# Graph network edge and node update followed by product-key expert lookup

A Trainium2 kernel in raw Bass, and a series of changes to it. Each change is traced through the code, then its result is given.

The first block normalizes node tiles of R rows, transposes them and stores the products `P_d` and `Q_d`, while vector marks edges whose destination occurs earlier in the same edge tile. `edges` then runs one of two variants, chosen by `shared`: it gathers rows of `P_d` and `Q_d`, applies two layers and scatter-adds into the two `agg_d` tables. The last block updates each node from its aggregate and looks up `PICKS` expert rows per node. Within a block the five engine streams run on rotating slots ordered only by semaphores. Between blocks, waits that close or open a stream order most of the DMAs that the next block relies on.

## The inputs

The reference program's inputs, by name, type and shape:

~~~text
x: float32 [1250, 512]
src: int32 [21250]
dst: int32 [21250]
edge_attr_64: float32 [21250, 64]
L0_gnn_W1: float32 [1088, 512]
L0_gnn_b1: float32 [512]
L0_gnn_W2: float32 [512, 512]
L0_gnn_b2: float32 [512]
L0_gnn_W3: float32 [1024, 512]
L0_gnn_b3: float32 [512]
L0_gnn_W4: float32 [512, 512]
L0_gnn_b4: float32 [512]
L0_gnn_gamma: float32 [512]
L0_gnn_beta: float32 [512]
L0_ffn_Wq: float32 [512, 1024]
L0_ffn_bq: float32 [1024]
L0_ffn_keys: float32 [8, 2, 256, 64]
L0_ffn_w_down: float32 [65536, 512]
L0_ffn_w_up: float32 [65536, 512]
~~~

## The kernel

This version passes the check below. Parts that the changes do not touch are left out, as marked.

~~~python
import concourse.bass as bass
from concourse import mybir
from contextlib import ExitStack
def gnn_peer_kernel(nc, x, src_cols, dst_cols, dst_row, ea_t, W1, b1, W2, b2, W3, b3, W4, b4,
                    gamma, beta, Wq, bq_cols, keys_t, w_du, out):
    f32 = mybir.dt.float32
    i32, u32 = mybir.dt.int32, mybir.dt.uint32
    ALU = mybir.AluOpType
    ACT = mybir.ActivationFunctionType
    AX = mybir.AxisListType.X
    NODES, D = x.shape
    EC, EDGES = ea_t.shape
    R = src_cols.shape[0]
    NT = NODES // R
    ET = EDGES // R
    KC = D // 128
    HEADS, TOPK = 8, 8
    HALF = keys_t.shape[0] // 2
    NKEYS = keys_t.shape[1] // HEADS
    PICKS = HEADS * TOPK
    CPT = ET // NT
    EPS = 1e-5
    LN2 = 0.6931471805599453
    ACT_TABLES = "natural_log_exp_and_others"
    UMAX = 1e9
    WIDE = 33546
    DSLOTS = 8
    RING = 24
    assert NT * R == NODES and ET * R == EDGES and CPT * NT == ET and NT % 2 == 0
    ctx = ExitStack()
    with ctx:
        def sb(name, shape, dt=f32):
            return ctx.enter_context(nc.sbuf_tensor(name, shape, dt))
        def sem(name):
            return ctx.enter_context(nc.semaphore(name))
        def sems(name, n):
            return [sem(f"{name}{k}") for k in range(n)]
        def static(i):
            return isinstance(i, int)
        def need(eng, s, value):
            if not isinstance(value, int) or value > 0:
                eng.wait_ge(s, value)
# ... lines 43 to 46 left out
        P_d = nc.dram_tensor("P_d", (NODES, D), f32, kind="Internal").ap()
        Q_d = nc.dram_tensor("Q_d", (NODES, D), f32, kind="Internal").ap()
        xn_d = nc.dram_tensor("xn_d", (NODES, D), f32, kind="Internal").ap()
        agg_d = [nc.dram_tensor(f"agg{k}_d", (NODES + R, D), f32, kind="Internal").ap() for k in range(2)]
# ... lines 51 to 76 left out
        banks = [ctx.enter_context(nc.psum_tensor(f"bank{k}", [128, 512], f32)) for k in range(8)]
        w3a, w4 = w1a[:, 0:KC, :], w1a[:, KC:2 * KC, :]
        def carve(at, rows, *dims):
            n = 1
            for d in dims:
                n *= d
            v = wide[0:rows, at:at + n]
            if len(dims) == 2:
                v = v.rearrange("p (a b) -> p a b", a=dims[0])
            elif len(dims) == 3:
                v = v.rearrange("p (a b c) -> p a b c", a=dims[0], b=dims[1])
            return v, at + n
        c_in, c_w1, c_cst, c_cst2 = sem("c_in"), sem("c_w1"), sem("c_cst"), sem("c_cst2")
        passed = sem("passed")
        c_idx, c_wlate = sem("c_idx"), sem("c_wlate")
        n_x, n_row = sems("n_x", 2), sems("n_row", 2)
        n_stat, n_mv, n_lv, n_rs, n_xn = (sem(n) for n in ("n_stat", "n_mv", "n_lv", "n_rs", "n_xn"))
        n_T, n_xt, n_mm, n_ev, n_evp = (sem(n) for n in ("n_T", "n_xt", "n_mm", "n_ev", "n_evp"))
        n_dc, n_dup, n_dd, n_m, n_sx = (sem(n) for n in ("n_dc", "n_dup", "n_dd", "n_m", "n_sx"))
        n_cs, n_any, n_sh = sem("n_cs"), sem("n_any"), sem("n_sh")
        n_st, n_sto, n_zero = sems("n_st", 2), sems("n_sto", 2), sem("n_zero")
        at = 0
        xt, at = carve(at, R, 2, D)
        xn, at = carve(at, R, 2, D)
        xnT, at = carve(at, 128, 2, KC, 128)
# ... lines 102 to 112 left out
        assert at <= WIDE
        def in_range(c, i, lo=0, hi=ET):
            return not static(i) or lo <= c < hi
        def rows_of(table, t):
            return table[bass.ds(t * R, R), :]
        with nc.Block() as block:
            @block.sync
            def _(sp):
                def load_x(c, i):
                    need(sp, n_xn, c + 2 * i - 1)
                    sp.dma_start(xt[:, c % 2, :], rows_of(x, c + 2 * i)).then_inc(n_x[c % 2], 16)
                def load_row(c, i):
                    need(sp, n_dup, (c + 2 * i - 1) * CPT)
                    sp.dma_start(rows0[:, c % 2, :],
                                 dst_row[0:1, bass.ds((c + 2 * i) * (CPT * R), CPT * R)]
                                 .to_broadcast([128, CPT * R])).then_inc(n_row[c % 2], 16)
                load_x(0, 0)
                for m in range(2):
                    sp.dma_start(w1a[:, m * KC:(m + 1) * KC, :],
                                 W1[m * D:(m + 1) * D, :].rearrange("(k p) n -> p k n", p=128)).then_inc(c_w1, 16)
                    if m == 0:
                        load_x(1, 0)
                for dst_, src_ in ((srcc, src_cols), (dsti, dst_cols)):
                    sp.dma_start(dst_[:, :], src_).then_inc(c_idx, 16)
                load_row(0, 0)
                load_row(1, 0)
                def step(c, i):
                    if not static(i):
                        load_x(c, i)
                        load_row(c, i)
                    t = c - 2
                    if t >= 0:
                        sp.wait_ge(n_ev, t + 2 * i + 1)
                        sp.wait_ge(n_evp, t + 2 * i + 1)
                        for k, table in enumerate((P_d, Q_d)):
                            sp.dma_start(rows_of(table, t + 2 * i), pq[:, t % 2, k, :]).then_inc(n_st[t % 2], 16)
                with sp.Fori(0, (NT - 2) // 2) as i:
                    step(2, i)
                    step(3, i)
                step(NT, 0)
                step(NT + 1, 0)
                for k in range(2):
                    sp.wait_ge(n_st[k], 32 * (NT // 2))
            @block.gpsimd
            def _(pool):
                pool.memset(ident[:, :], 0.0).then_inc(c_cst, 1)
                pool.memset(before[:, :], 1.0).then_inc(c_cst, 1)
                pool.wait_ge(c_cst, 2)
                pool.affine_select(out=ident[:, :], in_=ident[:, :], compare_op=ALU.not_equal, fill=1.0,
                                   base=0, pattern=[[-1, 128]], channel_multiplier=1).then_inc(c_cst, 1)
                pool.affine_select(out=before[:, :], in_=before[:, :], compare_op=ALU.is_gt, fill=0.0,
                                   base=0, pattern=[[-1, 128]], channel_multiplier=1).then_inc(c_cst, 1)
                pool.iota(dummy[:, :], [[0, 1]], base=NODES, channel_multiplier=1,
                          allow_small_or_imprecise_dtypes=True).then_inc(c_cst, 1)
                pool.iota(iota8[:, :], [[1, TOPK]], base=0, channel_multiplier=0,
                          allow_small_or_imprecise_dtypes=True).then_inc(c_cst, 1)
                pool.memset(eps[:, :], EPS).then_inc(c_cst, 1)
                pool.memset(ln2[:, :], LN2).then_inc(c_cst, 1)
                pool.memset(zero[:, :], 0.0).then_inc(c_cst, 1)
                pool.memset(ones[:, :], 1.0).then_inc(c_cst, 1)
            @block.scalar
            def _(act):
                act.preload_act_table_set(ACT_TABLES)
                row = lambda v: v.rearrange("(a n) -> a n", a=1).to_broadcast([128, D])
                act.wait_ge(c_cst, 10)
                act.dma_start(b1b, row(b1)).then_inc(c_in, 16)
                for a in agg_d:
                    act.dma_start(a[NODES:NODES + R, :], zero[:, :]).then_inc(n_zero, 16)
                def step(c, i):
                    if c < NT or not static(i):
                        s = c % 2
                        act.wait_ge(n_mv, c + 2 * i + 1)
                        act.activation(lv[:, s, 0:1], mv[:, s, 1:2], ACT.Ln, bias=eps[0:R, :]).then_inc(n_lv, 1)
                        act.wait_ge(n_lv, c + 2 * i + 1)
                        act.activation(lv[:, s, 1:2], lv[:, s, 0:1], ACT.Exp, scale=-0.5).then_inc(n_rs, 1)
                    t = c - 2
                    if t >= 0:
                        act.wait_ge(n_mm, t + 2 * i + 1)
                        need(act, n_st[t % 2], 32 * (t // 2 + i))
                        act.activation(pq[:, t % 2, 0, :], banks[2 + 2 * (t % 2)][0:R, :], ACT.Copy).then_inc(n_evp, 1)
                    if c < NT or not static(i):
                        act.wait_ge(n_T, c + 2 * i + 1)
                        need(act, n_mm, c + 2 * i - 1)
                        act.activation(xnT[:, c % 2, :, 0:R],
                                       banks[c % 2][:, :].rearrange("p (k r) -> p k r", k=KC)[:, :, 0:R],
                                       ACT.Copy).then_inc(n_xt, 1)
                        act.wait_ge(n_xn, c + 2 * i + 1)
                        act.dma_start(rows_of(xn_d, c + 2 * i), xn[:, c % 2, :]).then_inc(n_sto[c % 2], 16)
                        for a in agg_d:
                            act.dma_start(rows_of(a, c + 2 * i), zero[:, :]).then_inc(n_zero, 16)
                step(0, 0)
                step(1, 0)
                with act.Fori(0, (NT - 2) // 2) as i:
                    step(2, i)
                    step(3, i)
                step(NT, 0)
                act.dma_start(w1c[:, :], W1[2 * D:2 * D + EC, :]).then_inc(c_cst2, 16)
                act.dma_start(b2b, row(b2)).then_inc(c_cst2, 16)
                act.dma_start(w2[:, :, :], W2.rearrange("(k p) n -> p k n", p=128)).then_inc(c_cst2, 16)
                step(NT + 1, 0)
                act.wait_ge(n_zero, 16 * 2 * (NT + 1))
                act.wait_ge(n_sto[0], 16 * NT // 2)
                act.wait_ge(n_sto[1], 16 * NT // 2)
            @block.vector
            def _(dve):
                dve.wait_ge(c_cst, 10)
                def step(c, i):
                    n, s = c + 2 * i, c % 2
                    if c < NT or not static(i):
                        dve.wait_ge(n_x[s], 16 * (c // 2 + i + 1))
                        dve.bn_stats(st[:, s, :], xt[:, s, :]).then_inc(n_stat, 1)
                        wait_alone(dve, n_stat, n + 1)
                        dve.bn_aggr(mv[:, s, :], st[:, s, :]).then_inc(n_mv, 1)
                    t = c - 2
                    if t >= 0:
                        if t == 0:
                            dve.wait_ge(c_in, 16)
                        dve.wait_ge(n_mm, t + 2 * i + 1)
                        need(dve, n_st[t % 2], 32 * (t // 2 + i))
                        dve.tensor_tensor(pq[:, t % 2, 1, :], banks[3 + 2 * (t % 2)][0:R, :], b1b[0:R, :],
                                          ALU.add).then_inc(n_ev, 1)
                    if c < NT or not static(i):
                        dve.wait_ge(n_rs, n + 1)
                        need(dve, n_T, n - 1)
                        need(dve, n_sto[s], 16 * (c // 2 + i))
                        dve.tensor_scalar(xn[:, s, :], xt[:, s, :], mv[:, s, 0:1], lv[:, s, 1:2],
                                          ALU.subtract, ALU.mult).then_inc(n_xn, 1)
                    if c == 1:
                        dve.wait_ge(c_idx, 32)
                        dve.tensor_copy(dstf[:, :], dsti[:, :]).then_inc(n_sx, 1)
                        dve.wait_ge(n_sx, 1)
                    if in_range(c - 1, i, 0, NT):
                        m, t = n - 1, c - 1
                        dve.wait_ge(n_sx, m + 1)
                        dve.tensor_copy(dc[:, :], dstf[:, bass.ds(m * CPT, CPT)]).then_inc(n_dc, 1)
                        dve.wait_ge(n_dc, m + 1)
                        dve.wait_ge(n_row[t % 2], 16 * (t // 2 + i + 1))
                        for k in range(CPT):
                            need(dve, n_dup, m * CPT + k - 3)
                            dve.scalar_tensor_tensor(
                                hit[:, k % 4, :], rows0[0:R, t % 2, k * R:(k + 1) * R], dc[:, k:k + 1],
                                before[0:R, 0:R], ALU.is_equal, ALU.mult,
                                accum_out=cnt[:, bass.ds(m * CPT + k, 1)]).then_inc(n_dup, 1)
                        dve.tensor_scalar(dd[:, :], dc[:, :], -1.0, dummy[:, 0:1], ALU.mult, ALU.add).then_inc(n_dd, 1)
                        dve.wait_ge(n_dup, (m + 1) * CPT)
                        dve.wait_ge(n_dd, m + 1)
                        dve.scalar_tensor_tensor(mm[:, :], cnt[:, bass.ds(m * CPT, CPT)], 0.0, dd[:, :],
                                                 ALU.is_gt, ALU.mult).then_inc(n_m, 1)
                        dve.wait_ge(n_m, m + 1)
                        dve.tensor_tensor(sidx[:, bass.ds(m * CPT, CPT)], mm[:, :], dc[:, :], ALU.add).then_inc(n_sx, 1)
                step(0, 0)
                step(1, 0)
                with dve.Fori(0, (NT - 2) // 2) as i:
                    step(2, i)
                    step(3, i)
                step(NT, 0)
                dve.wait_ge(n_dup, ET)
                dve.tensor_reduce(cnts[:, :], cnt[:, :], AX, ALU.add).then_inc(n_cs, 1)
                step(NT + 1, 0)
                dve.wait_ge(n_any, 1)
                dve.tensor_scalar(shared[:, :], banks[0][0:1, 0:1], 1.0, None, ALU.min).then_inc(n_sh, 1)
                dve.wait_ge(n_sh, 1)
            @block.tensor
            def _(pe):
                pe.wait_ge(c_cst, 10)
                def step(c, i):
                    if c < NT or not static(i):
                        n = c + 2 * i
                        pe.wait_ge(n_xn, n + 1)
                        need(pe, n_xt, n - 1)
                        for k in range(KC):
                            last = pe.transpose(banks[c % 2][:, 128 * k:128 * k + R],
                                                xn[:, c % 2, 128 * k:128 * (k + 1)], ident[0:R, 0:R])
                        last.then_inc(n_T, 1)
                    t = c - 1
                    if t >= 0:
                        pe.wait_ge(n_xt, t + 2 * i + 1)
                        need(pe, n_ev, t + 2 * i - 1)
                        need(pe, n_evp, t + 2 * i - 1)
                        for m in range(2):
                            for k in range(KC):
                                last = pe.matmul(banks[2 + 2 * (t % 2) + m][0:R, :], xnT[:, t % 2, k, 0:R],
                                                 w1a[:, m * KC + k, :],
                                                 start=(k == 0), stop=(k == KC - 1))
                        last.then_inc(n_mm, 1)
                step(0, 0)
                pe.wait_ge(c_w1, 32)
                step(1, 0)
                with pe.Fori(0, (NT - 2) // 2) as i:
                    step(2, i)
                    step(3, i)
                step(NT, 0)
                pe.wait_ge(n_cs, 1)
                pe.wait_ge(n_xt, NT)
                pe.matmul(banks[0][:, 0:1], ones[:, :], cnts[:, :], start=True, stop=True).then_inc(n_any, 1)
        LAG = 4
        PASSES = ET + LAG
        FIRST, LAST = 12, ET - 2
# ... lines 311 to 340 left out
        def run(eng, step, first=0, last=ET + 9):
            for n in range(first, FIRST):
                step(n, 0)
            with eng.Fori(0, (LAST - FIRST) // 4) as i:
                for c in range(FIRST, FIRST + 4):
                    step(c, i)
            for n in range(LAST, last):
                step(n, 0)
        def edges(plain):
            HS = 4 if plain else 2
            with nc.Block() as block:
                @block.sync
                def _(sp):
                    def load(g, j):
                        if g < ET // 2:
                            need(sp, e_E, 2 * (g + 2 * j) - 2)
                            sp.dma_start(ea[:, g % 2, :], ea_t[:, bass.ds((g + 2 * j) * (2 * R), 2 * R)])\
                              .then_inc(e_ea[g % 2], 16)
                        q = -1 if plain else g - 3
                        if q >= 0:
                            need(sp, e_sel, 2 * (q + 2 * j) - 2)
                            sp.dma_start(rowb[:, q % 2, :],
                                         dst_row[0:1, bass.ds((q + 2 * j) * (2 * R), 2 * R)].to_broadcast([128, 2 * R]))\
                              .then_inc(e_row[q % 2], 16)
                    for g in range(5):
                        load(g, 0)
                    for dst_, src_ in ((w3x[:, :, :], W3[0:D, :]), (w3a, W3[D:2 * D, :]), (w4, W4), (wq[:, :, :], Wq)):
                        sp.dma_start(dst_, src_.rearrange("(k p) n -> p k n", p=128)).then_inc(c_wlate, 16)
                    sp.dma_start(keys[:, :], keys_t).then_inc(c_wlate, 16)
                    sp.dma_start(bqc[:, :], bq_cols).then_inc(c_wlate, 16)
                    for dst_, v in ((b3b, b3), (b4b, b4), (gab, gamma), (beb, beta)):
                        sp.dma_start(dst_[:, :], v.rearrange("(a n) -> a n", a=1).to_broadcast([128, D]))\
                          .then_inc(c_wlate, 16)
                    with sp.Fori(0, (ET // 2 - 5) // 2) as j:
                        load(5, j)
                        load(6, j)
                    for g in range(ET // 2, ET // 2 + 3):
                        load(g, 0)
                @block.gpsimd
                def _(pool):
                    def step(c, i):
                        if in_range(c + 2, i):
                            t, k = c + 2, (c + 2) % 4
                            need(pool, e_gat[k], 32 * (t // 4 + i))
                            wait_alone(pool, e_pre, t + 4 * i - 3)
                            pool.tensor_copy(gix[:, k, 0:1], srcc[:, bass.ds(t + 4 * i, 1)]).then_inc(e_ix, 1)
                            pool.tensor_copy(gix[:, k, 1:2], dsti[:, bass.ds(t + 4 * i, 1)]).then_inc(e_ix, 1)
                            wait_alone(pool, e_ix, 2 * (t + 4 * i) + 2)
                            for m, table in enumerate((P_d, Q_d)):
                                pool.indirect_dma_start(
                                    out=G[:, k, m, :], out_offset=None, in_=table,
                                    in_offset=bass.IndirectOffsetOnAxis(ap=gix[:, k, m:m + 1], axis=0),
                                    bounds_check=NODES - 1, oob_is_err=True).then_inc(e_gat[k], 16)
                        back = 8 if plain else 9
                        if in_range(c - back, i):
                            t, k = c - back, (c - back) % 4
                            wait_alone(pool, e_sc[t % 2], 16 * (t // 2 + 2 * i))
                            pool.tensor_copy(six[:, k, :], sidx[:, bass.ds(t + 4 * i, 1)]).then_inc(e_sci, 1)
                            pool.wait_ge(e_sci, t + 4 * i + 1)
                            if plain:
                                wait_alone(pool, e_h, t + 4 * i + LAG + 1)
                            else:
                                wait_alone(pool, e_ms, t + 4 * i + 1)
                            pool.indirect_dma_start(
                                out=agg_d[t % 2], out_offset=bass.IndirectOffsetOnAxis(ap=six[:, k, :], axis=0),
                                in_=H[:, k, D:2 * D] if plain else msum[:, k, :], in_offset=None,
                                bounds_check=NODES + R - 1, oob_is_err=True, compute_op=ALU.add)\
                                .then_inc(e_sc[t % 2], 16)
                    run(pool, step, first=-2)
                    for k in range(2):
                        pool.wait_ge(e_sc[k], 16 * (ET // 2))
                @block.scalar
                def _(act):
                    act.preload_act_table_set(ACT_TABLES)
                    def step(c, i):
                        n = c + 4 * i
                        if in_range(c - 3, i, 0, PASSES):
                            p = c - 3
                            lo, hi = span(p, i)
                            v = V[:, p % 2, lo:hi]
                            act.wait_ge(e_v, n - 2)
                            act.activation(v, v, ACT.Ln, bias=1.0).then_inc(e_ln, 1)
                        if in_range(c - 2, i, 0, PASSES):
                            p = c - 2
                            lo, hi = span(p, i)
                            if in_range(p, i):
                                act.wait_ge(e_pre, n - 1)
                            if in_range(p - LAG, i):
                                act.wait_ge(e_x2, n - 1 - LAG)
                            act.activation(U[:, p % 2, lo:hi], X[:, p % 4, lo:hi], ACT.Exp).then_inc(e_u, 1)
                        if in_range(c - 3, i, 0, PASSES):
                            act.wait_ge(e_ln, n - 2)
                            act.activation(v, v, ACT.Exp, bias=ln2[0:R, :], scale=-1.0).then_inc(e_r, 1)
                        if in_range(c - 2, i, 0, PASSES):
                            p = c - 2
                            lo, hi = span(p, i)
                            act.wait_ge(e_c, n - 1)
                            need(act, e_h, n - 3)
                            act.activation(V[:, p % 2, lo:hi], U[:, p % 2, lo:hi], ACT.Square).then_inc(e_v, 1)
                        if in_range(c - 4, i):
                            t = c - 4
                            act.wait_ge(e_T, n - 3)
                            need(act, e_W2, n - 5)
                            act.activation(hT[:, t % 2, :, 0:R],
                                           Tb[t % 2][:, :].rearrange("p (k r) -> p k r", k=KC)[:, :, 0:R],
                                           ACT.Copy).then_inc(e_hT, 1)
                        if not plain and in_range(c - 8, i):
                            t = c - 8
                            act.wait_ge(e_S, n - 7)
                            need(act, e_sc[t % 2], 16 * ((t - 4) // 2 + 2 * i + 1))
                            act.activation(msum[:, t % 4, :], Sb[t % 2][0:R, :], ACT.Copy).then_inc(e_ms, 1)
                    run(act, step)
                @block.vector
                def _(dve):
                    def step(c, i):
                        n = c + 4 * i
                        if in_range(c - 6, i):
                            t = c - 6
                            dve.wait_ge(e_W2, n - 5)
                            dve.tensor_tensor(X[:, (t + LAG) % 4, D:2 * D], Wb[t % 2][0:R, :], b2b[0:R, :],
                                              ALU.add).then_inc(e_x2, 1)
                        if in_range(c - 1, i):
                            t = c - 1
                            k = t % 4
                            dve.wait_ge(e_E, n)
                            dve.wait_ge(e_gat[k], 32 * (t // 4 + i + 1))
                            dve.tensor_tensor(X[:, k, 0:D], Eb[t % 2][0:R, :], G[:, k, 0, :], ALU.add).then_inc(e_a1, 1)
                            dve.wait_ge(e_a1, n)
                            dve.tensor_tensor(X[:, k, 0:D], X[:, k, 0:D], G[:, k, 1, :], ALU.add).then_inc(e_pre, 1)
                        if not plain and in_range(c - 7, i):
                            t = c - 7
                            dve.wait_ge(e_row[(t // 2) % 2], 16 * (t // 4 + i + 1))
                            dve.tensor_copy(dcol[:, t % 2, :], dstf[:, bass.ds(t + 4 * i, 1)]).then_inc(e_dcol, 1)
                            dve.wait_ge(e_dcol, n - 6)
                            need(dve, e_S, n - 8)
                            dve.tensor_scalar(sel[:, t % 2, :], rowb[0:R, (t // 2) % 2, (t % 2) * R:(t % 2 + 1) * R],
                                              dcol[:, t % 2, :], None, ALU.is_equal).then_inc(e_sel, 1)
                        if in_range(c - 2, i, 0, PASSES):
                            p = c - 2
                            lo, hi = span(p, i)
                            u = U[:, p % 2, lo:hi]
                            dve.wait_ge(e_u, n - 1)
                            dve.tensor_scalar(u, u, UMAX, 1.0, ALU.min, ALU.add).then_inc(e_c, 1)
                        if in_range(c - 3, i, 0, PASSES):
                            p = c - 3
                            lo, hi = span(p, i)
                            dve.wait_ge(e_r, n - 2)
                            need(dve, e_T, min(p - HS + 1, ET) if static(i) else n - 2 - HS)
                            if not plain:
                                need(dve, e_S, n - 2 - HS - LAG)
                            elif p >= HS + LAG:
                                dve.wait_ge(e_sc[p % 2], 16 * ((p - HS - LAG) // 2 + 2 * i + 1))
                            dve.scalar_tensor_tensor(H[:, p % HS, lo:hi], V[:, p % 2, lo:hi], 1.0, X[:, p % 4, lo:hi],
                                                     ALU.subtract, ALU.mult, reverse0=True).then_inc(e_h, 1)
                    dve.wait_ge(c_cst2, 48)
                    run(dve, step)
                @block.tensor
                def _(pe):
                    def step(c, i):
                        n = c + 4 * i
                        if in_range(c - 4, i):
                            t = c - 4
                            pe.wait_ge(e_h, n - 3)
                            need(pe, e_hT, n - 5)
                            for k in range(KC):
                                last = pe.transpose(Tb[t % 2][:, 128 * k:128 * k + R],
                                                    H[:, t % HS, 128 * k:128 * (k + 1)], ident[0:R, 0:R])
                            last.then_inc(e_T, 1)
                        if not plain and in_range(c - 8, i):
                            t = c - 8
                            pe.wait_ge(e_h, n - 3)
                            pe.wait_ge(e_sel, n - 7)
                            need(pe, e_ms, n - 9)
                            pe.matmul(Sb[t % 2][0:R, :], sel[:, t % 2, :], H[:, t % HS, D:2 * D],
                                      start=True, stop=True).then_inc(e_S, 1)
                        if in_range(c, i):
                            g = (c // 2) % 2
                            pe.wait_ge(e_ea[g], 16 * (c // 4 + i + 1))
                            need(pe, e_pre, n - 1)
                            pe.matmul(Eb[c % 2][0:R, :], ea[:, g, (c % 2) * R:(c % 2 + 1) * R], w1c[:, :],
                                      start=True, stop=True).then_inc(e_E, 1)
                        if in_range(c - 5, i):
                            t = c - 5
                            pe.wait_ge(e_hT, n - 4)
                            need(pe, e_x2, n - 6)
                            for k in range(KC):
                                last = pe.matmul(Wb[t % 2][0:R, :], hT[:, t % 2, k, 0:R], w2[:, k, :],
                                                 start=(k == 0), stop=(k == KC - 1))
                            last.then_inc(e_W2, 1)
                    pe.wait_ge(c_cst2, 48)
                    run(pe, step)
        two_of_a_node = nc.values_load(shared[:, :], min_val=0, max_val=1)
        with nc.If(two_of_a_node == 0):
            edges(True)
        with nc.Else():
            edges(False)
        m_in, m_in2 = sem("m_in"), sem("m_in2")
        m_Tx, m_xT, m_ag, m_T, m_aT, m_3, m_x = (sem(n) for n in ("m_Tx", "m_xT", "m_ag", "m_T", "m_aT", "m_3", "m_x"))
        m_u, m_c, m_v, m_ln, m_r, m_h = (sem(n) for n in ("m_u", "m_c", "m_v", "m_ln", "m_r", "m_h"))
        m_T2, m_hT, m_4, m_y1, m_y = (sem(n) for n in ("m_T2", "m_hT", "m_4", "m_y1", "m_y"))
        m_s, m_mv, m_lv, m_rs, m_ch, m_xf = (sem(n) for n in ("m_s", "m_mv", "m_lv", "m_rs", "m_ch", "m_xf"))
        f_w, f_out = sems("f_w", RING), sems("f_out", 2)
# ... lines 543 to 550 left out
        MU = A[:, 1, :]
# ... lines 552 to 592 left out
        FIN = 11
# ... lines 594 to 608 left out
        with nc.Block() as block:
            @block.sync
            def _(sp):
                def load(u):
                    need(sp, m_ch, 4 * u)
                    for k, table in enumerate((xn_d, x)):
                        sp.dma_start(XN[:, k, :], rows_of(table, u)).then_inc(m_in2, 16)
                    need(sp, m_h, u)
                    for k, table in enumerate(agg_d):
                        sp.dma_start(A[:, k, :], rows_of(table, u)).then_inc(m_in, 16)
                def store(t, s):
                    sp.wait_ge(f_o, t + 1)
                    sp.dma_start(rows_of(out, t), xr[:, s, :]).then_inc(f_out[s], 16)
                load(0)
                load(1)
                def tile(s, i, look, node):
                    t = 2 * i + s
                    if node:
                        load(t + 2)
                    if not static(t) or t > 0:
                        store(t - 1, 1 - s)
                run_tiles(sp, tile)
                store(NT - 1, 1)
                for s in range(2):
                    sp.wait_ge(f_out[s], 16 * (NT // 2))
            @block.gpsimd
            def _(pool):
                def tile(s, i, look, node):
                    t = 2 * i + s
                    wait_alone(pool, f_idx, t + 1)
                    for j in range(PICKS):
                        k = j % RING
                        if not static(t) or t * PICKS + j >= RING:
                            wait_alone(pool, f_pe, t * PICKS + before_in_slot(j) + 1)
                        pool.indirect_dma_start(
                            out=ring[k], out_offset=None, in_=w_du,
                            in_offset=bass.IndirectOffsetOnAxis(ap=idx[:, s, j:j + 1], axis=0),
                            bounds_check=NKEYS * NKEYS - 1, oob_is_err=True).then_inc(f_w[k], 16)
                run_tiles(pool, tile)
            @block.scalar
            def _(act):
                act.preload_act_table_set(ACT_TABLES)
                act.wait_ge(c_wlate, 160)
                def node_xn(u):
                    act.wait_ge(m_Tx, u + 1)
                    need(act, m_3, u)
                    act.activation(xnT3[:, :, 0:R], by_chunk(banks[3]), ACT.Copy).then_inc(m_xT, 1)
                def node_agg(u):
                    act.wait_ge(m_T, u + 1)
                    need(act, m_4, u)
                    act.activation(aT[:, :, 0:R], by_chunk(banks[2]), ACT.Copy).then_inc(m_aT, 1)
                def node_exp(u):
                    act.wait_ge(m_x, u + 1)
# ... lines 662 to 669 left out
                def node_h(u):
                    act.wait_ge(m_T2, u + 1)
                    act.wait_ge(m_3, u + 1)
                    act.activation(aT[:, :, 0:R], by_chunk(banks[2]), ACT.Copy).then_inc(m_hT, 1)
                def node_norm(u, m):
                    act.wait_ge(m_mv, 2 * u + m + 1)
# ... lines 676 to 684 left out
                def transposed(tq):
                    act.wait_ge(f_T, tq + 1)
                    act.activation(xqT[:, :, 0:R], by_chunk(banks[4]), ACT.Copy).then_inc(f_xT, 1)
                def keep_xf(tq, s):
                    act.wait_ge(m_xf, tq + 1)
# ... lines 690 to 752 left out
            def _(dve):
# ... lines 754 to 787 left out
                def node_xf(u):
                    dve.wait_ge(m_rs, 2 * u + 2)
                    need(dve, f_T, u)
                    need(dve, f_xc, u)
                    dve.tensor_scalar(xfn, x2n, mvy[:, 0:1], lvy[:, 1:2], ALU.subtract, ALU.mult).then_inc(m_xf, 1)
                def node_rest(u):
                    for part in (node_x, node_clamp, node_mish, node_y, node_x2, node_xf):
# ... lines 795 to 809 left out
                def finish(tq, s):
# ... lines 811 to 834 left out
                    dve.scalar_tensor_tensor(idx[:, s, :], hi_f.rearrange("p h k -> p (h k)"), float(NKEYS),
                                             lo_f.rearrange("p h k -> p (h k)"), ALU.mult, ALU.add).then_inc(f_idx, 1)
                    dve.wait_ge(f_e, tq + 1)
                    link(dve.tensor_reduce(es, ex, AX, ALU.add))
# ... lines 839 to 843 left out
                NODE_PARTS = (node_sum, node_x, node_clamp, node_mish, node_y, None, node_x2, node_xf)
                def output(t, s):
                    dve.wait_ge(f_xr, t + 1)
                    dve.wait_ge(f_pe, (t + 1) * PICKS)
                    dve.tensor_tensor(xr[:, s, :], banks[s][0:R, :], xr[:, s, :], ALU.add).then_inc(f_o, 1)
                dve.wait_ge(c_wlate, 160)
                node_sum(0)
# ... lines 851 to 857 left out
                def tile(s, i, look, node):
# ... lines 859 to 861 left out
                    for h in range(HEADS):
# ... lines 863 to 872 left out
                        dve.scalar_tensor_tensor(vals[:, h % 2, :], inner[:, h % 2, :], 0.0, prob[:, s, h, :],
                                                 ALU.max, ALU.mult).then_inc(f_val, 1)
                        if look and 1 <= h <= 4:
                            look_up_head(t + 1, 2 * h - 2)
# ... lines 877 to 886 left out
            def _(pe):
                def transposes(bank, rows):
                    for k in range(KC):
                        last = pe.transpose(bank[:, 128 * k:128 * k + R], rows[:, 128 * k:128 * (k + 1)],
                                            ident[0:R, 0:R])
                    return last
                def products(bank, cols, w, first=True, last=True):
                    for k in range(KC):
                        product = pe.matmul(bank[0:R, :], cols[:, k, 0:R], w[:, k, :],
                                            start=(first and k == 0), stop=(last and k == KC - 1))
                    return product
                def node_Tx(u):
                    pe.wait_ge(m_in2, 32 * (u + 1))
                    need(pe, m_y1, u)
                    transposes(banks[3], XN[:, 0, :]).then_inc(m_Tx, 1)
                def node_T(u):
                    pe.wait_ge(m_ag, u + 1)
                    need(pe, m_hT, u)
                    transposes(banks[2], A[:, 0, :]).then_inc(m_T, 1)
                def node_w3x(u):
                    pe.wait_ge(m_xT, u + 1)
                    products(banks[3], xnT3, w3x, last=False)
                def node_w3(u):
                    pe.wait_ge(m_aT, u + 1)
                    products(banks[3], aT, w3a, first=False).then_inc(m_3, 1)
                def node_T2(u):
                    pe.wait_ge(m_h, u + 1)
                    transposes(banks[2], MX).then_inc(m_T2, 1)
                def node_w4(u):
                    pe.wait_ge(m_hT, u + 1)
                    pe.wait_ge(m_x, u + 1)
                    products(banks[3], aT, w4).then_inc(m_4, 1)
                def node_all(u):
                    for part in (node_Tx, node_T, node_w3x, node_w3, node_T2, node_w4):
                        part(u)
                def transposed(tq):
                    pe.wait_ge(m_xf, tq + 1)
                    need(pe, f_qs, tq * HEADS)
                    transposes(banks[4], xfn).then_inc(f_T, 1)
                def queries(tq, h):
                    q = tq * HEADS + h
                    pe.wait_ge(f_xT, tq + 1)
                    need(pe, f_qs, q - 1)
                    for k in range(KC):
                        last = pe.matmul(q_bank[h % 2][:, 0:R], wq[:, k, 128 * h:128 * (h + 1)], xqT[:, k, 0:R],
                                         start=(k == 0), stop=(k == KC - 1))
                    last.then_inc(f_q, 1)
                def scores(tq, h):
                    q = tq * HEADS + h
                    pe.wait_ge(f_qs, q + 1)
                    need(pe, f_top, q - 1)
                    for a in range(2):
                        half = slice(HALF * a, HALF * (a + 1))
                        if a:
                            pe.wait_ge(f_s, 2 * q + 1)
                        pe.matmul(s_bank[h % 2][0:R, NKEYS * a:NKEYS * (a + 1)], qh[half, h % 2, 0:R],
                                         keys[half, NKEYS * h:NKEYS * (h + 1)], start=True, stop=True).then_inc(f_s, 1)
                def keep_clock(n):
                    for _ in range(n):
                        pe.matmul(banks[1][:, :], ident[:, :], w3x[:, 0, :], start=True, stop=True)
                pe.wait_ge(c_wlate, 160)
                keep_clock(4)
                node_all(0)
                keep_clock(8)
                transposed(0)
                queries(0, 0)
                for h in range(HEADS):
                    if h + 1 < HEADS:
                        queries(0, h + 1)
                    scores(0, h)
                node_all(1)
                keep_clock(8)
                def tile(s, i, look, node):
                    t = 2 * i + s
                    for h in range(1, HEADS + 1):
                        if look and h == 1:
                            transposed(t + 1)
                        if node and h == 1:
                            node_Tx(t + 2)
                            node_T(t + 2)
                        if node and h == 4:
                            node_T2(t + 2)
                        if look and h <= 4:
                            for part in (queries, scores):
# ... lines 971 to 985 left out
def kernel(**inputs):
    import numpy as np
    import concourse.bacc as bacc
    from concourse import mybir as mb
    from concourse.bass_utils import run_bass_kernel_spmd
    a = {k: np.asarray(v) for k, v in inputs.items()}
    rows = 125
    src, dst, ea = a["src"], a["dst"], a["edge_attr_64"]
    keys = a["L0_ffn_keys"]
    heads, halves, n_keys, width = keys.shape
    laid = {
        "x": a["x"],
        "src_cols": src.reshape(rows, -1),
        "dst_cols": dst.reshape(rows, -1),
        "dst_row": dst.reshape(rows, -1).T.reshape(1, -1),
        "ea_t": ea.reshape(rows, -1, ea.shape[1]).transpose(2, 1, 0).reshape(ea.shape[1], -1),
        **{n: a[f"L0_gnn_{n}"] for n in ("W1", "b1", "W2", "b2", "W3", "b3", "W4", "b4", "gamma", "beta")},
        "Wq": a["L0_ffn_Wq"],
        "bq_cols": a["L0_ffn_bq"].reshape(heads, -1).T,
        "keys_t": keys.transpose(1, 3, 0, 2).reshape(halves * width, heads * n_keys),
        "w_du": np.concatenate([a["L0_ffn_w_down"], a["L0_ffn_w_up"]], axis=1),
    }
    nc = bacc.Bacc("TRN2", target_bir_lowering=False, num_devices=1)
    arrays, args = {}, []
    for name, v in laid.items():
        v = np.ascontiguousarray(v)
        arrays[f"in_{name}"] = v
        args.append(nc.dram_tensor(f"in_{name}", v.shape, mb.dt.from_np(v.dtype), kind="ExternalInput").ap())
    out = nc.dram_tensor("out_0", a["x"].shape, mb.dt.float32, kind="ExternalOutput").ap()
# ... lines 1015 to 1018 left out
~~~

## The check

Each version is built for the chip and then run in the instruction-level simulator with its race detector on. The run must end, and the outputs must be finite and agree with the reference within bounds. A version can fail by a data race (a PSUM bank conflict among them), a semaphore race, a deadlock, NaN or inf, wrong values, a read of memory that it has not written, or a refusal by the build. The simulator fills memory that was never written with NaN and refuses most reads of bytes that still belong to an earlier tile.

## Change 1, to the kernel above

This one passes the check and is taken as given; a later change starts from it.

~~~diff
--- before.py
+++ after.py
@@ -86,7 +86,7 @@
             elif len(dims) == 3:
                 v = v.rearrange("p (a b c) -> p a b c", a=dims[0], b=dims[1])
             return v, at + n
-        c_in, c_w1, c_cst, c_cst2 = sem("c_in"), sem("c_w1"), sem("c_cst"), sem("c_cst2")
+        c_in, c_w1, c_w3, c_cst, c_cst2 = sem("c_in"), sem("c_w1"), sem("c_w3"), sem("c_cst"), sem("c_cst2")
         passed = sem("passed")
         c_idx, c_wlate = sem("c_idx"), sem("c_wlate")
         n_x, n_row = sems("n_x", 2), sems("n_row", 2)
@@ -175,9 +175,14 @@
                 act.preload_act_table_set(ACT_TABLES)
                 row = lambda v: v.rearrange("(a n) -> a n", a=1).to_broadcast([128, D])
                 act.wait_ge(c_cst, 10)
-                act.dma_start(b1b, row(b1)).then_inc(c_in, 16)
-                for a in agg_d:
-                    act.dma_start(a[NODES:NODES + R, :], zero[:, :]).then_inc(n_zero, 16)
+                def later_needed():
+                    act.dma_start(b1b, row(b1)).then_inc(c_in, 16)
+                    act.dma_start(w1c[:, :], W1[2 * D:2 * D + EC, :]).then_inc(c_cst2, 16)
+                    act.dma_start(w2[:, :, :], W2.rearrange("(k p) n -> p k n", p=128)).then_inc(c_cst2, 16)
+                    act.dma_start(b2b, row(b2)).then_inc(c_cst2, 16)
+                    for a in agg_d:
+                        for k in range(NT + 1):
+                            act.dma_start(a[k * R:(k + 1) * R, :], zero[:, :]).then_inc(n_zero, 16)
                 def step(c, i):
                     if c < NT or not static(i):
                         s = c % 2
@@ -198,21 +203,18 @@
                                        ACT.Copy).then_inc(n_xt, 1)
                         act.wait_ge(n_xn, c + 2 * i + 1)
                         act.dma_start(rows_of(xn_d, c + 2 * i), xn[:, c % 2, :]).then_inc(n_sto[c % 2], 16)
-                        for a in agg_d:
-                            act.dma_start(rows_of(a, c + 2 * i), zero[:, :]).then_inc(n_zero, 16)
                 step(0, 0)
+                later_needed()
                 step(1, 0)
                 with act.Fori(0, (NT - 2) // 2) as i:
                     step(2, i)
                     step(3, i)
                 step(NT, 0)
-                act.dma_start(w1c[:, :], W1[2 * D:2 * D + EC, :]).then_inc(c_cst2, 16)
-                act.dma_start(b2b, row(b2)).then_inc(c_cst2, 16)
-                act.dma_start(w2[:, :, :], W2.rearrange("(k p) n -> p k n", p=128)).then_inc(c_cst2, 16)
                 step(NT + 1, 0)
                 act.wait_ge(n_zero, 16 * 2 * (NT + 1))
                 act.wait_ge(n_sto[0], 16 * NT // 2)
                 act.wait_ge(n_sto[1], 16 * NT // 2)
+                act.wait_ge(c_cst2, 16 * 3)
             @block.vector
             def _(dve):
                 dve.wait_ge(c_cst, 10)
@@ -492,7 +494,6 @@
                                 dve.wait_ge(e_sc[p % 2], 16 * ((p - HS - LAG) // 2 + 2 * i + 1))
                             dve.scalar_tensor_tensor(H[:, p % HS, lo:hi], V[:, p % 2, lo:hi], 1.0, X[:, p % 4, lo:hi],
                                                      ALU.subtract, ALU.mult, reverse0=True).then_inc(e_h, 1)
-                    dve.wait_ge(c_cst2, 48)
                     run(dve, step)
                 @block.tensor
                 def _(pe):
@@ -527,7 +528,6 @@
                                 last = pe.matmul(Wb[t % 2][0:R, :], hT[:, t % 2, k, 0:R], w2[:, k, :],
                                                  start=(k == 0), stop=(k == KC - 1))
                             last.then_inc(e_W2, 1)
-                    pe.wait_ge(c_cst2, 48)
                     run(pe, step)
         two_of_a_node = nc.values_load(shared[:, :], min_val=0, max_val=1)
         with nc.If(two_of_a_node == 0):
~~~

## Change 2, on top of change 1

~~~diff
--- before.py
+++ after.py
@@ -239,29 +239,25 @@
                         need(dve, n_sto[s], 16 * (c // 2 + i))
                         dve.tensor_scalar(xn[:, s, :], xt[:, s, :], mv[:, s, 0:1], lv[:, s, 1:2],
                                           ALU.subtract, ALU.mult).then_inc(n_xn, 1)
-                    if c == 1:
-                        dve.wait_ge(c_idx, 32)
-                        dve.tensor_copy(dstf[:, :], dsti[:, :]).then_inc(n_sx, 1)
-                        dve.wait_ge(n_sx, 1)
-                    if in_range(c - 1, i, 0, NT):
-                        m, t = n - 1, c - 1
-                        dve.wait_ge(n_sx, m + 1)
-                        dve.tensor_copy(dc[:, :], dstf[:, bass.ds(m * CPT, CPT)]).then_inc(n_dc, 1)
-                        dve.wait_ge(n_dc, m + 1)
-                        dve.wait_ge(n_row[t % 2], 16 * (t // 2 + i + 1))
+                        if c == 0:
+                            dve.wait_ge(c_idx, 32)
+                            dve.tensor_copy(dstf[:, :], dsti[:, :]).then_inc(n_sx, 1)
+                            dve.wait_ge(n_sx, 1)
+                        dve.tensor_copy(dc[:, :], dstf[:, bass.ds(n * CPT, CPT)]).then_inc(n_dc, 1)
+                        dve.wait_ge(n_dc, n + 1)
+                        dve.wait_ge(n_row[s], 16 * (c // 2 + i + 1))
                         for k in range(CPT):
-                            need(dve, n_dup, m * CPT + k - 3)
+                            need(dve, n_dup, n * CPT + k - 3)
                             dve.scalar_tensor_tensor(
-                                hit[:, k % 4, :], rows0[0:R, t % 2, k * R:(k + 1) * R], dc[:, k:k + 1],
-                                before[0:R, 0:R], ALU.is_equal, ALU.mult,
-                                accum_out=cnt[:, bass.ds(m * CPT + k, 1)]).then_inc(n_dup, 1)
+                                hit[:, k % 4, :], rows0[0:R, s, k * R:(k + 1) * R], dc[:, k:k + 1], before[0:R, 0:R],
+                                ALU.is_equal, ALU.mult, accum_out=cnt[:, bass.ds(n * CPT + k, 1)]).then_inc(n_dup, 1)
                         dve.tensor_scalar(dd[:, :], dc[:, :], -1.0, dummy[:, 0:1], ALU.mult, ALU.add).then_inc(n_dd, 1)
-                        dve.wait_ge(n_dup, (m + 1) * CPT)
-                        dve.wait_ge(n_dd, m + 1)
-                        dve.scalar_tensor_tensor(mm[:, :], cnt[:, bass.ds(m * CPT, CPT)], 0.0, dd[:, :],
-                                                 ALU.is_gt, ALU.mult).then_inc(n_m, 1)
-                        dve.wait_ge(n_m, m + 1)
-                        dve.tensor_tensor(sidx[:, bass.ds(m * CPT, CPT)], mm[:, :], dc[:, :], ALU.add).then_inc(n_sx, 1)
+                        dve.wait_ge(n_dup, (n + 1) * CPT)
+                        dve.wait_ge(n_dd, n + 1)
+                        dve.scalar_tensor_tensor(mm[:, :], cnt[:, bass.ds(n * CPT, CPT)], 0.0, dd[:, :], ALU.is_gt, ALU.mult).then_inc(n_m, 1)
+                        dve.wait_ge(n_m, n + 1)
+                        dve.tensor_tensor(sidx[:, bass.ds(n * CPT, CPT)], mm[:, :], dc[:, :], ALU.add)\
+                           .then_inc(n_sx, 1)
                 step(0, 0)
                 step(1, 0)
                 with dve.Fori(0, (NT - 2) // 2) as i:
~~~

The change runs the duplicate search for tile n in vector step n instead of one step later, and drops the n_sx wait before dc is written. Two things are to be checked: whether the previous tile's reads of dc are ordered before the copy that overwrites it, and whether the n_row and n_dup waits between load_row and the vector step can all be met in the new order.

The last reader of `dc` for tile n-1 is the `tensor_tensor` into `sidx`, which ends vector step n-1. In step n, `bn_stats` and `bn_aggr` are issued after it and the latter raises `n_mv` to n+1. Scalar waits for that, runs `Ln`, then `Exp`, and raises `n_rs` to n+1. Vector passes `dve.wait_ge(n_rs, n + 1)` before the new copy into `dc`. VectorE is a strict FIFO, so the completed `bn_aggr` puts the earlier read behind it. The search now sits inside `if c < NT or not static(i):`, so no copy lacks this chain.

`load_row` for tile n waits for `n_dup` of (n-1)·CPT, which is the end of the search for tile n-2 in vector step n-2. The sync stores ahead of it wait for `n_ev` of n-2, raised by the addition into `pq` in step n-1, before that step's search. Neither needs tile n's row. Tiles 0 and 1 load rows without a wait, and `c_idx` reaches 32 from two loads that sync issues before its loop. Every wait can be met.

Verdict: it passes the check.

Result: the version passed the check.

## Change 3, to the kernel above

~~~diff
--- before.py
+++ after.py
@@ -492,7 +492,6 @@
                                 dve.wait_ge(e_sc[p % 2], 16 * ((p - HS - LAG) // 2 + 2 * i + 1))
                             dve.scalar_tensor_tensor(H[:, p % HS, lo:hi], V[:, p % 2, lo:hi], 1.0, X[:, p % 4, lo:hi],
                                                      ALU.subtract, ALU.mult, reverse0=True).then_inc(e_h, 1)
-                    dve.wait_ge(c_cst2, 48)
                     run(dve, step)
                 @block.tensor
                 def _(pe):
@@ -527,7 +526,6 @@
                                 last = pe.matmul(Wb[t % 2][0:R, :], hT[:, t % 2, k, 0:R], w2[:, k, :],
                                                  start=(k == 0), stop=(k == KC - 1))
                             last.then_inc(e_W2, 1)
-                    pe.wait_ge(c_cst2, 48)
                     run(pe, step)
         two_of_a_node = nc.values_load(shared[:, :], min_val=0, max_val=1)
         with nc.If(two_of_a_node == 0):
~~~

The change deletes the waits for c_cst2 to reach 48 that preceded run in the vector and tensor streams of edges. Two things are to be checked: whether the w1c and w2 loads are ordered before the tensor matmuls that read them, and whether the b2b load is ordered before the vector addition that writes X.

Scalar issues the `w1c`, `b2b` and `w2` loads after `step(NT, 0)`, each adding 16 to `c_cst2`. The scalar stream then ends on waits for `n_zero` and the two `n_sto` semaphores. Those count the zeroing and `xn_d` stores, all issued before the three loads. The DMA page of the Trainium skill states that completion is not FIFO per issuing engine, and in any case an earlier DMA's count says nothing of a later one. With the two deleted lines gone, no printed line waits on `c_cst2`.

In `edges`, tensor's `step(0, 0)` reaches the matmul into `Eb[0]` after one wait, `e_ea[0]` at 16, which sync raises for the `ea` load. `need(pe, e_pre, n - 1)` has -1 and emits nothing. The matmul reads `w1c` while its load may be in flight. `w2` is unordered too, first read in step 5.

`b2b` is a further fault: vector reads it from step 6, after `e_W2`, which only counts tensor products. That chain starts with the matmul on `w1c`, so the race on `w1c` is met first.

Verdict: it fails with a data race.

Result: the version failed with a data race.

~~~text
RaceCondition: Single-core race (core 0)
READ(w1c) without proper synchronization with prior op WRITE(w1c) that updates c_cst2 to 16, but this READ only waited on c_cst2 >= 0. The prior op is SDMA packets on HWDGE queue of Activation (qActDynamicHW) engines 0,1,2,3,4,5,6,7,8,9,10,11,12,13,14,15 (#33 on engine 0).
Prior Instruction I-241 : ACT DMACopy out=[dt.float32@w1c_set:[[512, 64], [1, 512]]] in=[dt.float32@in_W1_set+524288:[[512, 64], [1, 512]]] queue=qActDynamicHW mode=Copy oob_is_err=True cce_op=AluOpType.bypass single_packet=False ant_dge_precooked=False  update:S[c_cst2]+=16
[cut]
~~~

## Change 4, to the kernel above

~~~diff
--- before.py
+++ after.py
@@ -86,7 +86,7 @@
             elif len(dims) == 3:
                 v = v.rearrange("p (a b c) -> p a b c", a=dims[0], b=dims[1])
             return v, at + n
-        c_in, c_w1, c_cst, c_cst2 = sem("c_in"), sem("c_w1"), sem("c_cst"), sem("c_cst2")
+        c_in, c_w1, c_w3, c_cst, c_cst2 = sem("c_in"), sem("c_w1"), sem("c_w3"), sem("c_cst"), sem("c_cst2")
         passed = sem("passed")
         c_idx, c_wlate = sem("c_idx"), sem("c_wlate")
         n_x, n_row = sems("n_x", 2), sems("n_row", 2)
@@ -213,6 +213,7 @@
                 act.wait_ge(n_zero, 16 * 2 * (NT + 1))
                 act.wait_ge(n_sto[0], 16 * NT // 2)
                 act.wait_ge(n_sto[1], 16 * NT // 2)
+                act.wait_ge(c_cst2, 16 * 3)
             @block.vector
             def _(dve):
                 dve.wait_ge(c_cst, 10)
@@ -995,10 +996,10 @@
     heads, halves, n_keys, width = keys.shape
     laid = {
         "x": a["x"],
-        "src_cols": src.reshape(rows, -1),
-        "dst_cols": dst.reshape(rows, -1),
-        "dst_row": dst.reshape(rows, -1).T.reshape(1, -1),
-        "ea_t": ea.reshape(rows, -1, ea.shape[1]).transpose(2, 1, 0).reshape(ea.shape[1], -1),
+        "src_cols": src.reshape(-1, rows).T,
+        "dst_cols": dst.reshape(-1, rows).T,
+        "dst_row": dst.reshape(1, -1),
+        "ea_t": ea.T,
         **{n: a[f"L0_gnn_{n}"] for n in ("W1", "b1", "W2", "b2", "W3", "b3", "W4", "b4", "gamma", "beta")},
         "Wq": a["L0_ffn_Wq"],
         "bq_cols": a["L0_ffn_bq"].reshape(heads, -1).T,
~~~

The change groups consecutive edges into each tile in the host layout, declares c_w3, and adds a scalar wait on c_cst2 at the end of the node block. Two things are to be checked: whether src_cols, dst_cols, dst_row and ea_t put each edge at the same tile and partition, and whether sidx names no row twice within a tile on the branch shared selects.

With `rows` = 125 = R, `src.reshape(-1, rows).T` puts edge t·R + r at partition r, column t, and `dst_cols` does the same. `dst.reshape(1, -1)` has that edge at position t·R + r, and column t·R + r of `ea.T` is the same edge; `np.ascontiguousarray` makes the transposes dense. `load_row` takes CPT·R positions per step and `load` takes 2·R, both in tile order. All four arrays agree, so the sums differ only in order, though `shared` may select the other branch.

`before` keeps 1 where the partition exceeds the column, so `cnt` counts earlier edges of the tile with the same destination. `sidx` is the destination where `cnt` is 0 and `dummy`, NODES + r, elsewhere. Each destination thus stays once, and each dummy row belongs to one partition, within the NODES + R rows. If any count is positive, `shared` is 1 and `edges(False)` scatters `msum`, where `sel` has summed all rows of a destination. If none is, the destinations within each tile are distinct for `edges(True)`.

`c_w3` is never used, and the closing wait needs 48, which three loads of 16 supply.

Verdict: it passes the check.

Result: the version passed the check.

## Change 5, on top of change 4

~~~diff
--- before.py
+++ after.py
@@ -86,7 +86,7 @@
             elif len(dims) == 3:
                 v = v.rearrange("p (a b c) -> p a b c", a=dims[0], b=dims[1])
             return v, at + n
-        c_in, c_w1, c_w3, c_cst, c_cst2 = sem("c_in"), sem("c_w1"), sem("c_w3"), sem("c_cst"), sem("c_cst2")
+        c_in, c_w1, c_cst, c_cst2 = sem("c_in"), sem("c_w1"), sem("c_cst"), sem("c_cst2")
         passed = sem("passed")
         c_idx, c_wlate = sem("c_idx"), sem("c_wlate")
         n_x, n_row = sems("n_x", 2), sems("n_row", 2)
@@ -213,7 +213,6 @@
                 act.wait_ge(n_zero, 16 * 2 * (NT + 1))
                 act.wait_ge(n_sto[0], 16 * NT // 2)
                 act.wait_ge(n_sto[1], 16 * NT // 2)
-                act.wait_ge(c_cst2, 16 * 3)
             @block.vector
             def _(dve):
                 dve.wait_ge(c_cst, 10)
~~~

The change removes the c_w3 semaphore and the scalar wait for c_cst2 to reach 48 at the end of the node block. Two things are to be checked: whether the c_cst2 waits in edges order the w1c, w2 and b2b loads before every reader, and whether no remaining code refers to c_w3.

The three loads after `step(NT, 0)` add 16 each to `c_cst2`, 48 in all, and no other printed line adds to it. Their printed readers in `edges` are tensor, with `w1c` in the matmul into `Eb` and `w2` in the one into `Wb`, and vector, with `b2b` in the addition into `X`. Both streams execute their own `wait_ge(c_cst2, 48)` directly before `run`, in either variant of `edges`, since both come from the same function. 48 can be reached only when all 16 increments of each load have arrived, so all three have landed before the first read. The scalar wait at the end of the node block was a second guard on the same count; `n_zero` and `n_sto` still close that stream.

`c_w3` stood only in the tuple assignment that the diff restores. The kernel above never declares that name, and no line added with it outside that assignment names it, so no instruction can refer to it. The five-name assignment is now four names with four `sem` calls. Nothing lost its semaphore.

Verdict: it passes the check.

Result: the version passed the check.

## Change 6, on top of change 2

~~~diff
--- before.py
+++ after.py
@@ -86,7 +86,7 @@
             elif len(dims) == 3:
                 v = v.rearrange("p (a b c) -> p a b c", a=dims[0], b=dims[1])
             return v, at + n
-        c_in, c_w1, c_w3, c_cst, c_cst2 = sem("c_in"), sem("c_w1"), sem("c_w3"), sem("c_cst"), sem("c_cst2")
+        c_in, c_w1, c_cst, c_cst2 = sem("c_in"), sem("c_w1"), sem("c_cst"), sem("c_cst2")
         passed = sem("passed")
         c_idx, c_wlate = sem("c_idx"), sem("c_wlate")
         n_x, n_row = sems("n_x", 2), sems("n_row", 2)
@@ -175,14 +175,9 @@
                 act.preload_act_table_set(ACT_TABLES)
                 row = lambda v: v.rearrange("(a n) -> a n", a=1).to_broadcast([128, D])
                 act.wait_ge(c_cst, 10)
-                def later_needed():
-                    act.dma_start(b1b, row(b1)).then_inc(c_in, 16)
-                    act.dma_start(w1c[:, :], W1[2 * D:2 * D + EC, :]).then_inc(c_cst2, 16)
-                    act.dma_start(w2[:, :, :], W2.rearrange("(k p) n -> p k n", p=128)).then_inc(c_cst2, 16)
-                    act.dma_start(b2b, row(b2)).then_inc(c_cst2, 16)
-                    for a in agg_d:
-                        for k in range(NT + 1):
-                            act.dma_start(a[k * R:(k + 1) * R, :], zero[:, :]).then_inc(n_zero, 16)
+                act.dma_start(b1b, row(b1)).then_inc(c_in, 16)
+                for a in agg_d:
+                    act.dma_start(a[NODES:NODES + R, :], zero[:, :]).then_inc(n_zero, 16)
                 def step(c, i):
                     if c < NT or not static(i):
                         s = c % 2
@@ -203,13 +198,17 @@
                                        ACT.Copy).then_inc(n_xt, 1)
                         act.wait_ge(n_xn, c + 2 * i + 1)
                         act.dma_start(rows_of(xn_d, c + 2 * i), xn[:, c % 2, :]).then_inc(n_sto[c % 2], 16)
+                        for a in agg_d:
+                            act.dma_start(rows_of(a, c + 2 * i), zero[:, :]).then_inc(n_zero, 16)
                 step(0, 0)
-                later_needed()
                 step(1, 0)
                 with act.Fori(0, (NT - 2) // 2) as i:
                     step(2, i)
                     step(3, i)
                 step(NT, 0)
+                act.dma_start(w1c[:, :], W1[2 * D:2 * D + EC, :]).then_inc(c_cst2, 16)
+                act.dma_start(b2b, row(b2)).then_inc(c_cst2, 16)
+                act.dma_start(w2[:, :, :], W2.rearrange("(k p) n -> p k n", p=128)).then_inc(c_cst2, 16)
                 step(NT + 1, 0)
                 act.wait_ge(n_zero, 16 * 2 * (NT + 1))
                 act.wait_ge(n_sto[0], 16 * NT // 2)
@@ -490,6 +489,7 @@
                                 dve.wait_ge(e_sc[p % 2], 16 * ((p - HS - LAG) // 2 + 2 * i + 1))
                             dve.scalar_tensor_tensor(H[:, p % HS, lo:hi], V[:, p % 2, lo:hi], 1.0, X[:, p % 4, lo:hi],
                                                      ALU.subtract, ALU.mult, reverse0=True).then_inc(e_h, 1)
+                    dve.wait_ge(c_cst2, 48)
                     run(dve, step)
                 @block.tensor
                 def _(pe):
@@ -524,6 +524,7 @@
                                 last = pe.matmul(Wb[t % 2][0:R, :], hT[:, t % 2, k, 0:R], w2[:, k, :],
                                                  start=(k == 0), stop=(k == KC - 1))
                             last.then_inc(e_W2, 1)
+                    pe.wait_ge(c_cst2, 48)
                     run(pe, step)
         two_of_a_node = nc.values_load(shared[:, :], min_val=0, max_val=1)
         with nc.If(two_of_a_node == 0):
~~~

The change replaces later_needed with per-step agg_d zeroing, an early b1b load and late w1c, b2b and w2 loads, restores the c_cst2 waits in edges, and removes c_w3. Two things are to be checked: whether the DMAs counted by n_zero cover every row of both agg_d tables before edges scatters, and whether w1c, b2b and w2 land before their readers, in bytes free by then.

Scalar zeroes rows NODES to NODES + R of both tables before `step(0, 0)`, which is 2 DMAs. Steps 0 and 1 and the loop with c = 2 and 3 over (NT - 2) // 2 trips zero `rows_of(a, c + 2 * i)` for tiles 0 to NT-1, which is 2·NT DMAs. Together they cover NODES + R rows of each table and add 16 · 2 · (NT + 1), the value that closes the scalar stream before `edges` scatters. The source `zero` is ready, since `act.wait_ge(c_cst, 10)` covers all ten constant instructions.

`b1b` is issued first and gives `c_in` the 16 that vector's step 2 waits for. `w1c`, `b2b` and `w2` add 48 to `c_cst2`, and vector and tensor wait for 48 before `run`, ahead of every read. The version it starts from loads the same bytes after `step(0, 0)`, beside nearly the whole node block, so no node buffer shares them. `edges` reads all three for every tile, so its own buffers cannot lie there either. `c_w3` had no use besides its declaration, and the vector search is untouched.

Verdict: it passes the check.

Result: the version passed the check.
